# Reordering the hand-over from attention pipeline to MLP, with a different PSUM bank for the first projection half and new staging buffers for the fc2 weights

A Trainium2 kernel in raw Bass, reviewed for correctness before it was run.

## The reference

~~~python
import numpy as np
import jax
import jax.numpy as jnp
def _softmax(x, axis=-1):
    return jax.nn.softmax(x, axis=axis)
def _gelu(x):
    return jax.nn.gelu(x, approximate=True)
def _silu(x):
    return jax.nn.silu(x)
def _sigmoid(x):
    return jax.nn.sigmoid(x)
def _layernorm(x, axis=-1, eps=1e-05):
    m = jnp.mean(x, axis=axis, keepdims=True)
    v = jnp.var(x, axis=axis, keepdims=True)
    return (x - m) / jnp.sqrt(v + eps)
def _scatter_add(tgt, idx, src, axis=0):
    return tgt.at[idx].add(src)
def _segment_sum(src, seg, n):
    return jax.ops.segment_sum(src, seg, n)
kernel_name = 'mk_xattn_seq_d1_seqx_r2_fdf5a8'
def setup_inputs(seed: int=0):
    np.random.seed(seed)
    _w = jnp.asarray
    def _rec_inputs():
        import jax
        import jax.numpy as jnp
        _rk = jax.random.key(seed)
        x = -0.0002928 + 1 * jax.random.normal(jax.random.fold_in(_rk, 1), (2, 2048, 512), jnp.float32)
        _lenS = 2048 - jax.random.randint(jax.random.fold_in(_rk, 7), (2,), 0, max(1, 2048 // 4) + 1, jnp.int32)
        _lenS2 = 77 - jax.random.randint(jax.random.fold_in(_rk, 8), (2,), 0, max(1, 77 // 4) + 1, jnp.int32)
        _ctx_1024P = jax.random.normal(jax.random.fold_in(_rk, 11), (2, 16, 512), jnp.float32)
        _ctx_1024c = jax.random.dirichlet(jax.random.fold_in(_rk, 511), 0.3 * jnp.ones((16,), jnp.float32), (2, 77))
        _ctx_1024t = jnp.einsum('bsk,bkd->bsd', _ctx_1024c, _ctx_1024P)
        _ctx_1024t = _ctx_1024t * jax.lax.rsqrt(jnp.mean(jnp.square(_ctx_1024t)) + 1e-12) * 0.953939
        ctx_1024 = -1.39393e-06 + 0.999914 * (_ctx_1024t + 0.3 * jax.random.normal(jax.random.fold_in(_rk, 611), (2, 77, 512), jnp.float32))
        _validS = jnp.arange(2048)[None, :] < _lenS[:, None]
        _validS2 = jnp.arange(77)[None, :] < _lenS2[:, None]
        _causal = jnp.tril(jnp.ones((2048, 2048), dtype=bool))
        mask_BxSxS2_bk0 = jnp.logical_not(jnp.broadcast_to(_validS2[:, None, :], (2, 2048, 77)))
        return (x, ctx_1024, mask_BxSxS2_bk0)
    x, ctx_1024, mask_BxSxS2_bk0 = _rec_inputs()
    def _L0_xattn_setup():
        import jax, jax.numpy as jnp
        import numpy as np
        EPS = 1e-05
        def layer_norm(x, w, b):
            mu = jnp.mean(x, axis=-1, keepdims=True)
            var = jnp.var(x, axis=-1, keepdims=True)
            return (x - mu) * jax.lax.rsqrt(var + EPS) * w + b
        key = jax.random.key(seed)
        ks = jax.random.split(key, 12)
        B, N, M, C = (2, 1024, 1024, 512)
        H = 16
        hid = 4 * C
        s = lambda d: 1.0 / np.sqrt(d)
        return {'x': jax.random.normal(ks[0], (B, N, C), jnp.float32), 'context': jax.random.normal(ks[1], (B, M, C), jnp.float32), 'xa_mask': jax.random.bernoulli(ks[2], 0.1, (B, N, M)), 'qn_w': jnp.ones((C,), jnp.float32), 'qn_b': jnp.zeros((C,), jnp.float32), 'cn_w': jnp.ones((C,), jnp.float32), 'cn_b': jnp.zeros((C,), jnp.float32), 'n2_w': jnp.ones((C,), jnp.float32), 'n2_b': jnp.zeros((C,), jnp.float32), 'q_w': jax.random.normal(ks[3], (C, C), jnp.float32) * s(C), 'kv_w': jax.random.normal(ks[4], (C, 2 * C), jnp.float32) * s(C), 'proj_w': jax.random.normal(ks[5], (C, C), jnp.float32) * s(C), 'proj_b': jnp.zeros((C,), jnp.float32), 'fc1_w': jax.random.normal(ks[6], (C, hid), jnp.float32) * s(C), 'fc1_b': jnp.zeros((hid,), jnp.float32), 'fc2_w': jax.random.normal(ks[7], (hid, C), jnp.float32) * s(hid), 'fc2_b': jnp.zeros((C,), jnp.float32)}
    _L0_xattn_all = _L0_xattn_setup()
    _L0_xattn_in = {k: v for k, v in _L0_xattn_all.items() if k in ('qn_w', 'qn_b', 'cn_w', 'cn_b', 'n2_w', 'n2_b', 'q_w', 'kv_w', 'proj_w', 'proj_b', 'fc1_w', 'fc1_b', 'fc2_w', 'fc2_b')}
    del _L0_xattn_all
    return {'x': x, 'ctx_1024': ctx_1024, 'mask_BxSxS2_bk0': mask_BxSxS2_bk0, 'L0_xattn_qn_w': _L0_xattn_in['qn_w'], 'L0_xattn_qn_b': _L0_xattn_in['qn_b'], 'L0_xattn_cn_w': _L0_xattn_in['cn_w'], 'L0_xattn_cn_b': _L0_xattn_in['cn_b'], 'L0_xattn_n2_w': _L0_xattn_in['n2_w'], 'L0_xattn_n2_b': _L0_xattn_in['n2_b'], 'L0_xattn_q_w': _L0_xattn_in['q_w'], 'L0_xattn_kv_w': _L0_xattn_in['kv_w'], 'L0_xattn_proj_w': _L0_xattn_in['proj_w'], 'L0_xattn_proj_b': _L0_xattn_in['proj_b'], 'L0_xattn_fc1_w': _L0_xattn_in['fc1_w'], 'L0_xattn_fc1_b': _L0_xattn_in['fc1_b'], 'L0_xattn_fc2_w': _L0_xattn_in['fc2_w'], 'L0_xattn_fc2_b': _L0_xattn_in['fc2_b']}
def reference(x, ctx_1024, mask_BxSxS2_bk0, L0_xattn_qn_w, L0_xattn_qn_b, L0_xattn_cn_w, L0_xattn_cn_b, L0_xattn_n2_w, L0_xattn_n2_b, L0_xattn_q_w, L0_xattn_kv_w, L0_xattn_proj_w, L0_xattn_proj_b, L0_xattn_fc1_w, L0_xattn_fc1_b, L0_xattn_fc2_w, L0_xattn_fc2_b):
    import jax
    import jax.numpy as jnp
    def _L0_xattn_ref(x, context, xa_mask, qn_w, qn_b, cn_w, cn_b, n2_w, n2_b, q_w, kv_w, proj_w, proj_b, fc1_w, fc1_b, fc2_w, fc2_b):
        import jax, jax.numpy as jnp
        import numpy as np
        EPS = 1e-05
        def layer_norm(x, w, b):
            mu = jnp.mean(x, axis=-1, keepdims=True)
            var = jnp.var(x, axis=-1, keepdims=True)
            return (x - mu) * jax.lax.rsqrt(var + EPS) * w + b
        B, N, C = x.shape
        M = context.shape[1]
        H = 16
        D = C // H
        scale = D ** (-0.5)
        xq = layer_norm(x, qn_w, qn_b)
        ctx = layer_norm(context, cn_w, cn_b)
        q = (xq @ q_w).reshape(B, N, H, D)
        kv = (ctx @ kv_w).reshape(B, M, 2, H, D)
        k, v = (kv[:, :, 0], kv[:, :, 1])
        attn = jnp.einsum('bnhd,bmhd->bhnm', q, k) * scale
        neg = -jnp.finfo(attn.dtype).max
        attn = jnp.where(xa_mask[:, None, :, :], neg, attn)
        attn = jax.nn.softmax(attn, axis=-1)
        out = jnp.einsum('bhnm,bmhd->bnhd', attn, v).reshape(B, N, C)
        out = out @ proj_w + proj_b
        x = x + out
        h = layer_norm(x, n2_w, n2_b)
        h = jax.nn.gelu(h @ fc1_w + fc1_b, approximate=False) @ fc2_w + fc2_b
        return x + h
    x = _L0_xattn_ref(x, ctx_1024, mask_BxSxS2_bk0, L0_xattn_qn_w, L0_xattn_qn_b, L0_xattn_cn_w, L0_xattn_cn_b, L0_xattn_n2_w, L0_xattn_n2_b, L0_xattn_q_w, L0_xattn_kv_w, L0_xattn_proj_w, L0_xattn_proj_b, L0_xattn_fc1_w, L0_xattn_fc1_b, L0_xattn_fc2_w, L0_xattn_fc2_b)
    return x
_drawn_inputs = setup_inputs
def setup_inputs(seed=0):
    import zlib
    import numpy as np
    out = dict(_drawn_inputs(seed))
    spreads = {'L0_xattn_qn_w': (1.0, 0.2),
     'L0_xattn_qn_b': (0.0, 0.401),
     'L0_xattn_cn_w': (1.0, 0.2),
     'L0_xattn_cn_b': (0.0, 0.1),
     'L0_xattn_n2_w': (1.0, 0.2),
     'L0_xattn_n2_b': (0.0, 0.1),
     'L0_xattn_proj_b': (0.0, 0.1),
     'L0_xattn_fc1_b': (0.0, 0.1),
     'L0_xattn_fc2_b': (0.0, 0.1)}
    factors = {}
    for name, (base, spread) in spreads.items():
        noise = np.random.default_rng([zlib.crc32(name.encode()), seed]).standard_normal(out[name].shape)
        drawn = base * np.exp(spread * noise) if base else spread * noise
        out[name] = jnp.asarray(drawn.astype(out[name].dtype))
    for name, factor in factors.items():
        out[name] = (out[name] * factor).astype(out[name].dtype)
    return out
~~~

## The kernel before

This version passed the check below.

Parts that the change does not touch are left out, as marked.

~~~python
import concourse.bass as bass
from concourse import mybir
F32 = mybir.dt.float32
F32R = mybir.dt.float32r
U8 = mybir.dt.uint8
ALU = mybir.AluOpType
ACT = mybir.ActivationFunctionType
AX = mybir.AxisListType
P = 128
EPS = 1e-5
FLT_MAX = 3.4028234663852886e38
HI, LO = 0, 1
PRODUCTS = ((HI, HI), (LO, HI), (HI, LO))
class Unit:
    def __init__(self, q, u):
        self.q, self.u = q, u
    def plus(self, d):
        return Unit(self.q + (self.u + d) // 2, (self.u + d) % 2)
    def slot(self):
        return (self.q % 2) * 2 + self.u
class Count:
    def __init__(self, nc, name, per, start=0):
        self.sem, self.per, self.start = nc.alloc_semaphore(name), per, start
# ... lines 24 to 30 left out
class Tally:
    def __init__(self, nc, name, per):
        self.sem, self.per = nc.alloc_semaphore(name), per
# ... lines 34 to 38 left out
def build_block(nc, x, ctx, mask, qn_w, qn_b, cn_w, cn_b, n2_w, n2_b, q_w, kv_w, proj_w, proj_b,
                fc1_w, fc1_b, fc2_w, fc2_b, out):
    B, N, C = x.shape
    M = ctx.shape[1]
    HID = fc1_w.shape[1]
    H = 16
    D = C // H
    SCALE = D ** -0.5
    KT = C // P
    HG = P // D
    GM = HG * M
    UT = 2
    UN = UT * P
    NU = B * N // UN
    START = [min(i * P, 2 * GM - P) for i in range(-(-2 * GM // P))]
    CHUNKS = [[i for i, r in enumerate(START) if r < GM], [i for i, r in enumerate(START) if r + P > GM]]
    NEW = [CHUNKS[0], [i for i in CHUNKS[1] if i not in CHUNKS[0]]]
    NC = len(CHUNKS[0])
    NP = 2 * NC + len(NEW[1])
    assert len(CHUNKS[1]) == NC and NEW[1] == list(range(NC, len(START))) and KT == 4
    SB = 512
    TB = 2 * SB
    BT = TB // P
    NB = B * N // TB
    JT = HID // P
    SETS = JT // 2
# ... lines 65 to 67 left out
    x2_dram = nc.dram_tensor("x2_scratch", [B * N, C], F32, kind="Internal").ap()
# ... lines 69 to 73 left out
    w1_scr = nc.dram_tensor("w1_scratch", [SETS, P, 7 * 4 * P], F32, kind="Internal").ap()
    w2_scr = nc.dram_tensor("w2_scratch", [SETS, P, 4 * C], F32, kind="Internal").ap()
# ... lines 76 to 101 left out
    PT = [at(f"PT{s}", [P, NP, UN], F32R) for s in "hl"]
# ... lines 103 to 161 left out
    bank = [nc.alloc_psum_tensor(f"bank{i}", [P, 512], F32) for i in range(8)]
    bA, bS, bT, bV = bank[0:2], bank[2:4], bank[4:6], bank[6:8]
    bY, bX = bank[6:8], bank[4]
    def sem(name):
        return nc.alloc_semaphore(name)
# ... lines 167 to 199 left out
    t_proj = count("t_proj", UT, 1)
    v_res = count("v_res", UT, 2)
    t_xT = count("t_xT", UT)
    a_xT = count("a_xT", UT)
# ... lines 204 to 208 left out
    p_rstd = count("p_rstd", 1)
    v_xhat = count("v_xhat", UT)
    p_projb = count("p_projb", UT)
    p_neg = count("p_neg", 1)
    counts1 = [v_scores, t_probT, v_probT, t_av, t_proj, v_res, t_q, v_q]
    d_w1 = [sem("d_w1_0"), sem("d_w1_1")]
    d_w2 = [sem("d_w2_0"), sem("d_w2_1")]
    d_w1st = [sem("d_w1st0"), sem("d_w1st1")]
    d_w2st = [sem("d_w2st0"), sem("d_w2st1")]
    d_w1raw, d_w2raw, d_fc2b = sem("d_w1raw"), sem("d_w2raw"), sem("d_fc2b")
    d_h = [sem("d_h0"), sem("d_h1")]
    d_acc = [sem(f"d_acc{t}") for t in range(BT)]
    d_out = [sem(f"d_out{t}") for t in range(BT)]
    def tally(name, per):
        return Tally(nc, name, per)
    p_sum, a_w1, v_w1 = tally("p_sum", 4 * SETS), tally("a_w1", 4 * SETS), tally("v_w1", 4 * SETS)
    a_w2, p_w2 = tally("a_w2", SETS), tally("p_w2", SETS)
    v_hbn, v_hmv, v_hve = tally("v_hbn", BT), tally("v_hmv", BT), tally("v_hve", BT)
    p_hrs, v_hhat, t_hT, a_raw = tally("p_hrs", BT), tally("v_hhat", BT), tally("t_hT", BT), tally("a_raw", BT)
    p_T, a_hop, v_hop = tally("p_T", 4), tally("a_hop", 7), tally("v_hop", 7)
    t_M = tally("t_M", 7 * SETS)
    a_cp, v_c = tally("a_cp", SETS), tally("v_c", 7 * SETS)
# ... lines 231 to 241 left out
    LOOP = (0, NU - 4 - BT)
# ... lines 243 to 256 left out
    TILES = {1: (0, 1), 2: (2,), 3: (3, 4), 4: (5,), 5: (6, 7)}
    C_S4, C_S3, C_S2, C_S1, C_A11, C_A12, C_A22 = range(7)
    GROUPS = ((slice(C_A11, C_A22), w1raw[:, 0, :, :]), (slice(C_A22, 7), w1raw[:, 1, 1:2, :]),
              (slice(C_S1, C_A11), sums[:, C_S1:C_A11, :]), (slice(0, C_S1), sums[:, 0:C_S1, :]))
    FIRST, SECOND = slice(0, SB), slice(SB, TB)
    B11, B12, B21, B22 = raw[:, 0:2, FIRST], raw[:, 0:2, SECOND], raw[:, 2:4, FIRST], raw[:, 2:4, SECOND]
    T3 = B12
    HOPS = (B11, B21, T1[:, :, :], T2[:, :, :], T3, B22, T4[:, :, :])
    HOP_T = (None, None, 0, 2, 1, None, 3)
    M1, M2, M5, M6, M7, M3, M4 = range(7)
    MULS = ((C_A11, bank[0]), (C_A12, bank[1]), (C_S1, bank[2]), (C_S2, bank[3]), (C_S3, bank[5]), (C_S4, bank[0]),
            (C_A22, bank[1]))
    C11, U2, U3, U4, C12, C22, C21 = range(7)
    ADDS = ((0, M2, 1), (1, M6, 1), (2, M7, 1), (1, M5, 1), (1, M3, 1), (3, M5, 2), (2, M4, 2))
    GS = ((0, C11, 0, FIRST), (1, C12, 0, SECOND), (3, C22, 1, SECOND), (2, C21, 1, FIRST))
    def y_of(b, s, n):
        return T2[:, 0, :] if isinstance(b, int) and b == 0 and s == 0 and n == 3 else ybuf[n][:, :]
    def w2_in(s):
        return T1 if s == 0 else w2raw
    def bias2(b):
        return T2[:, 1, :] if isinstance(b, int) and b == 0 else fc2b[:, :]
    def w1_slot(s):
        return (s + 1) % 2
    def load_count(block, s):
        return (block - 1) * (16 * SETS // 2) + 16 * (s // 2 + 1)
    PLACES = []
    for odd in range(2):
        for n, i in enumerate(CHUNKS[odd]):
            for h in range(HG):
                head0, own0 = odd * GM + h * M, START[i - 1] + P if i else 0
                r0, r1 = max(head0, own0), min(head0 + M, START[i] + P)
                if r0 < r1:
                    PLACES.append((odd, n, h, r0, r1))
    def s_bank(i, prep):
        return bS[i % 2] if prep is None else (bS + bT)[i % 4]
    def slot(g_, i):
        return (g_ // 2 * len(START) + i) % NP
    def new_slots(g_):
        i, n = slot(g_, NEW[g_ % 2][0]), len(NEW[g_ % 2])
        assert i + n <= NP
        return slice(i, i + n), n
    last_unit = static(NU - 1)
    last_even = static(NU - 2)
    def key_block(part, h2, h):
        v = kbd[part][h * D:(h + 1) * D, :, 2 * h2:2 * h2 + 2, h * M:(h + 1) * M]
# ... lines 302 to 307 left out
    def sync_program(sp):
# ... lines 309 to 343 left out
        def step(k, more=True):
            v_res.wait(sp, k, UT - 1)
            sp.dma_start(x2_units[k.u][:, bass.ds(k.q, 1), :, :],
                         xr[:, bass.ds(k.slot(), 1), :, :]).then_inc(d_x2st, 16)
            if more:
                sp.wait_ge(d_x2st, k.q * 32 + (k.u * 16 + 16))
                load_x(k.plus(4))
                load_mask(k.plus(4))
        def load_h(block, t):
            t_hT.wait(sp, block, t - 2)
            sp.dma_start(hring[t % 2][:, :].unsqueeze(1),
                         x2_tiles[:, bass.ds(block, 1), t, :]).then_inc(d_h[t % 2], 16)
        def load_w1raw(s):
            if s > 0:
                v_w1.wait(sp, 0, 4 * s - 3)
                p_sum.wait(sp, 0, 4 * s - 1)
            for half in range(2):
                sp.dma_start(w1raw[:, half, :, :].rearrange("p a (k n) -> p (a k) n", n=P),
                             fc1_v[s + half * SETS]).then_inc(d_w1raw, 16)
        def load_w2raw(s):
            if s == 0:
                v_hop.wait(sp, 0, 2)
                p_T.wait(sp, 0, 2)
            elif s == 1:
                sp.wait_ge(d_x2st, 16 * NU)
            else:
                p_w2.wait(sp, 0, s - 1)
            for half in range(2):
                sp.dma_start(w2_in(s)[:, half, :], fc2_v[s + half * SETS]).then_inc(d_w2raw, 16)
        def store_w1(s):
            v_w1.wait(sp, 0, 4 * s + 3)
            sp.dma_start(w1_scr[s], f32(w1r[:, w1_slot(s), :, :, :]).rearrange("p c d n -> p (c d n)")).then_inc(
                d_w1st[w1_slot(s)], 16)
        def store_w2(s):
            p_w2.wait(sp, 0, s)
            sp.dma_start(w2_scr[s], f32(w2r[:, s % 2, :, :, :]).rearrange("p j d n -> p (j d n)")).then_inc(d_w2st[s % 2], 16)
        def load_w1(block, s):
            t_M.wait(sp, block, 7 * (s - 2) + 6)
# ... lines 382 to 386 left out
        def load_acc(block, t):
            sp.dma_start(acc[t][:, :].unsqueeze(1), x2_tiles[:, bass.ds(block, 1), t, :]).then_inc(d_acc[t], 16)
        def store_out(block, t):
            v_acc.wait(sp, block, BT * (SETS - 1) + t)
            sp.dma_start(out_tiles[:, bass.ds(block, 1), t, :], acc[t][:, :].unsqueeze(1)).then_inc(d_out[t], 16)
        def load_fc2b(b):
            sp.dma_start(bias2(b), fc2_b.rearrange("(a c) -> a c", a=1).to_broadcast([P, C])).then_inc(d_fc2b, 16)
        units(0, 2, sp, step)
        load_w1raw(0)
        for n in range(2, NU - 1):
            if 0 <= n - LOOP[1] + 1 < BT:
                load_h(0, n - LOOP[1] + 1)
            step(static(n), more=n + 4 < NU)
        load_w1raw(1)
        load_w2raw(0)
        v_hop.wait(sp, 0, 3)
        p_T.wait(sp, 0, 3)
        load_fc2b(0)
        store_w1(0)
        t_proj.wait(sp, last_unit, UT - 1)
        p_projb.wait(sp, last_unit, UT - 1)
        for t in range(BT):
            load_acc(0, t)
        step(last_unit, more=False)
        def block(b, before, first=False, last=False):
            for s in range(SETS):
                if first and s == 0:
                    load_w1raw(2)
                    load_w2raw(1)
                    load_fc2b(1)
                    store_w1(1)
                if not last and s == 0:
                    load_h(b + 1, 0)
                    load_h(b + 1, 1)
                if not first and s == 0:
                    for t in range(BT + 2):
                        if t < BT:
                            store_out(before, t)
                        if t >= 2:
                            sp.wait_ge(d_out[t - 2], b * 16)
                            load_acc(b, t - 2)
                    load_w1(b, 2)
                if first:
# ... lines 430 to 433 left out
                    store_w2(s)
                if not last:
                    for t in TILES.get(s, ()):
                        if t + 2 < BT:
# ... lines 438 to 462 left out
    def gpsimd_program(pool):
# ... lines 464 to 472 left out
        def may_negate(n):
            pool.wait_ge(d_mask[n.u], n.q * 16 + 16)
            v_scores.wait(pool, n.plus(-2), UT * KT - 1)
        def negative(n):
            pool.tensor_scalar(negm[:, n.u, :, :], mask_in[:, n.u, :, :], -FLT_MAX, 1.0, ALU.mult,
                               ALU.mult).then_inc(p_neg.sem, 1)
        def step(k, back=False, scores=False, front=False, norm=False, prep=None,
                 norm2=None, held=None, tail=None):
            def add_projb(n, t):
                v = xr[:, bass.ds(n.slot(), 1), t, :]
                pool.tensor_tensor(v, v, projb[:, :].unsqueeze(1), ALU.add).then_inc(p_projb.sem, 1)
            def x_rstd():
                n = k.plus(3)
                v_veps.wait(pool, n, 0)
                v_xhat.wait(pool, n.plus(-1), UT - 1)
                power(rstd[:, :], veps[:, :], P).then_inc(p_rstd.sem, 1)
            def less_max(t):
# ... lines 490 to 505 left out
            if prep == "q":
                v_xhat.wait(pool, k.plus(2), UT - 1)
                zero_values(0)
                zero_values(1)
# ... lines 510 to 513 left out
            if prep == "scores":
                may_negate(k.plus(2))
                negative(k.plus(2))
                x_rstd()
                v_max.wait(pool, k.plus(1), 1)
                less_max(1).then_inc(p_less.sem, 1)
                probs(0)
# ... lines 521 to 523 left out
            if front:
                may_negate(k.plus(2))
            if back and tail != 2:
                add_projb(k, 0)
            if front:
                negative(k.plus(2))
            if back and tail != 2:
                add_projb(k, 1)
            if norm2 is not None:
                h_rstd(0, norm2)
            if norm:
                x_rstd()
            if tail == -2:
                w1_sums(0)
            if tail == -1:
                hop_T(0, (0, 1))
            if tail == 0:
                hop_T(0, (2, 3))
            if tail == 1:
                add_projb(last_unit, 0)
                add_projb(last_unit, 1)
            if scores:
                v_max.wait(pool, k.plus(1), 1)
                less_max(1).then_inc(p_less.sem, 1)
            if scores:
                for t in range(UT):
# ... lines 550 to 555 left out
        def w1_sums(s):
            pool.wait_ge(d_w1raw, 32 * (s + 1))
            v_w1.wait(pool, 0, 4 * s - 1)
            a11, a12, a21, a22 = (w1raw[:, i, j:j + 1, :] for i in range(2) for j in range(2))
# ... lines 560 to 567 left out
        def hop_T(b, which):
            if 0 in which:
                a_raw.wait(pool, b, BT - 1)
                v_hop.wait(pool, b, -1)
                a_hop.wait(pool, b, -1)
                pool.tensor_tensor(T1[:, :, :], B12, B11, ALU.subtract).then_inc(p_T.sem, 1)
            if 1 in which:
                pool.tensor_tensor(T3, B22, B12, ALU.subtract).then_inc(p_T.sem, 1)
            if 2 in which:
                p_T.wait(pool, b, 0)
                pool.tensor_tensor(T2[:, :, :], B22, T1[:, :, :], ALU.subtract).then_inc(p_T.sem, 1)
            if 3 in which:
                p_T.wait(pool, b, 2)
                pool.tensor_tensor(T4[:, :, :], B21, T2[:, :, :], ALU.subtract).then_inc(p_T.sem, 1)
        def w2_lo(s):
            a_w2.wait(pool, 0, s)
            pool.tensor_tensor(w2r[:, s % 2, :, LO, :], w2_in(s)[:, :, :], f32(w2r[:, s % 2, :, HI, :]),
                               ALU.subtract).then_inc(p_w2.sem, 1)
        def acc_bias(b, t):
            pool.wait_ge(d_acc[t], b * 16 + 16)
            pool.tensor_tensor(acc[t][:, :], acc[t][:, :], bias2(b), ALU.add).then_inc(p_acc.sem, 1)
        pipeline(pool, step)
        def block(b, before, first=False, last=False):
            for s in range(SETS):
                if not last and s == SETS - 2:
# ... lines 593 to 597 left out
                if s == 0:
                    pool.wait_ge(d_fc2b, 16 if first else 32)
                    for t in range(BT):
                        acc_bias(b, t)
# ... lines 602 to 605 left out
    def scalar_program(act):
# ... lines 607 to 619 left out
        def wp_hi(k):
            if k == 0:
                act.wait_ge(d_pw, 16)
            act.activation(wp[HI][:, k, :], praw[:, k, :], ACT.Copy).then_inc(a_wp, 1)
        def values_hi(b):
            act.wait_ge(t_vals, b + 1)
# ... lines 626 to 635 left out
        def wq_hi(k):
            act.wait_ge(d_qk[k], 16)
            act.activation(wq[HI][:, k, :], qraw[:, k, :], ACT.Copy, scale=wscale[:, k:k + 1]).then_inc(a_wq, 1)
        def step(k, back=False, scores=False, front=False, norm=False, prep=None,
                 norm2=None, held=None, tail=None):
            b, s, f = k, k.plus(1), k.plus(2)
            def x_hi(t):
                t_xT.wait(act, f, t)
                t_q.wait(act, f.plus(-1), UT - 1)
                act.activation(xT[HI][:, :, t * P:(t + 1) * P], bA[t][:, :].rearrange("p (k n) -> p k n", k=KT),
                               ACT.Copy).then_inc(a_xT.sem, 1)
# ... lines 647 to 652 left out
            def prob_hi(g_):
                for t in range(UT):
                    i = g_ * UT + t
                    if i == 0:
                        t_av.wait(act, b.plus(-1), KT - 1)
                    if i == (KT - 1) * UT:
                        t_av.wait(act, b, 0)
# ... lines 660 to 664 left out
            def av_hi(g_):
                if g_ == 0:
                    t_proj.wait(act, b.plus(-1), UT - 1)
                t_av.wait(act, b, g_)
                act.activation(aT[HI][:, g_, :], bV[g_ % 2][:, 0:UN], ACT.Copy).then_inc(a_av.sem, 1)
            def exps(t, lo, hi):
                if lo == 0:
# ... lines 672 to 775 left out
        def w1_hi(s, i):
            place, v = GROUPS[i]
            if i == 0:
                act.wait_ge(d_w1raw, 32 * (s + 1))
                if s == 0:
                    act.wait_ge(d_x2st, 16 * (NU - 2))
                elif s == 1:
                    t_probT.wait(act, last_even, KT * UT - 1)
                    t_av.wait(act, last_even, KT - 1)
                else:
                    t_M.wait(act, 0, 7 * (s - 2) + 6)
                    act.wait_ge(d_w1st[w1_slot(s)], 16 * (s // 2))
            if i == 2:
                p_sum.wait(act, 0, 4 * s)
            if i == 3:
                p_sum.wait(act, 0, 4 * s + 3)
                if s == 0:
                    t_av.wait(act, last_even, KT - 1)
            act.activation(w1r[:, w1_slot(s), place, HI, :], v, ACT.Copy).then_inc(a_w1.sem, 1)
        def w2_hi(s):
            act.wait_ge(d_w2raw, 32 * (s + 1))
            if s >= 2:
                t_fc2.wait(act, 0, BT * (s - 1) - 1)
                act.wait_ge(d_w2st[s % 2], 16 * (s // 2))
            act.activation(w2r[:, s % 2, :, HI, :], w2_in(s)[:, :, :], ACT.Copy).then_inc(a_w2.sem, 1)
        def h_raw(b, t):
            t_hT.wait(act, b, t)
            if t == 0:
                v_hop.wait(act, b, -1)
            bank_ = bA[0] if isinstance(b, int) and b == 0 else bX
            for k in range(KT):
                i = act.activation(raw[:, k, t * P:(t + 1) * P], bank_[:, k * P:(k + 1) * P], ACT.Identity,
                                   bias=cols[:, N2B + k:N2B + k + 1], scale=cols[:, N2W + k:N2W + k + 1])
            i.then_inc(a_raw.sem, 1)
        def hop_hi(b, i):
            if i == 0:
                a_raw.wait(act, b, BT - 1)
            if HOP_T[i] is not None:
                p_T.wait(act, b, HOP_T[i])
            if isinstance(b, int) and b == 0:
                if i == 0:
# ... lines 817 to 819 left out
                if i == 6:
                    v_scores.wait(act, last_unit, UT * KT - 1)
            else:
                t_M.wait(act, b, i - 7)
# ... lines 824 to 828 left out
        def gelu(b, s, i):
# ... lines 830 to 836 left out
            a_gelu.wait(act, b, 4 * s + i)
            act.activation(gT[s % 2][:, half, HI, v], y, ACT.Copy).then_inc(a_ghi.sem, 1)
        pipeline(act, step)
        def block(b, before, first=False, last=False):
            for s in range(SETS):
                refill = not last and s == SETS - 1
# ... lines 843 to 872 left out
    def vector_program(dve):
# ... lines 874 to 923 left out
        def proj_weights(tiles):
            for k in tiles:
                dve.wait_ge(a_wp, k + 1)
                dve.tensor_tensor(wp[LO][:, k, :], praw[:, k, :], f32(wp[HI][:, k, :]), ALU.subtract).then_inc(v_wp, 1)
        def step(k, back=False, scores=False, front=False, norm=False, prep=None,
                 norm2=None, held=None, tail=None):
            b, s, f, n = k, k.plus(1), k.plus(2), k.plus(3)
            def masked(t, g_):
                i = t * KT + g_
                if i == 0:
                    p_neg.wait(dve, s, 0)
                    t_probT.wait(dve, s.plus(-2), KT * UT - 1)
                t_scores.wait(dve, s, i)
                dve.tensor_tensor(S[s.u][:, t, g_ * GM:(g_ + 1) * GM].rearrange("p (h m) -> p h m", h=HG),
                                  s_bank(i, prep)[:, 0:GM].rearrange("p (h m) -> p h m", h=HG),
                                  negm[:, s.u, t, :].unsqueeze(1).to_broadcast([P, HG, M]),
                                  ALU.add).then_inc(v_scores.sem, 1)
            def maximum(t):
                v_scores.wait(dve, s, (t + 1) * KT - 1)
                dve.tensor_reduce(nmax[:, s.u, t, :], S[s.u][:, t, :].rearrange("p (h m) -> p h m", h=H), AX.X,
                                  ALU.max, negate=True).then_inc(v_max.sem, 1)
# ... lines 945 to 964 left out
            def av_lo(g_):
                a_av.wait(dve, b, g_)
                dve.tensor_tensor(aT[LO][:, g_, :], bV[g_ % 2][:, 0:UN], f32(aT[HI][:, g_, :]),
                                  ALU.subtract).then_inc(v_av.sem, 1)
            def exp_sum():
                a_exp.wait(dve, s, 1)
# ... lines 971 to 988 left out
            def normed():
                p_rstd.wait(dve, n, 0)
                for t in range(UT):
                    t_xT.wait(dve, n.plus(-1), t)
                    dve.tensor_scalar(xhat[:, t:t + 1, :], xr[:, bass.ds(n.slot(), 1), t, :], mv[:, t, 0:1],
                                      rstd[:, t:t + 1], ALU.subtract, ALU.mult).then_inc(v_xhat.sem, 1)
            def residual(t):
                t_proj.wait(dve, b, t)
                p_projb.wait(dve, b, t)
                v = xr[:, bass.ds(b.slot(), 1), t, :]
                dve.tensor_tensor(v, bV[t][:, :].unsqueeze(1), v, ALU.add).then_inc(v_res.sem, 1)
            if prep == "rows":
                ctx_stats()
                ctx_variance()
                columns()
                stats((0,))
                ctx_normed()
                stats((1,))
                v_bn.wait(dve, n, UT - 1)
                variance()
                return
            if prep == "q":
                ctxT_half()
                n = f
                normed()
                n = k.plus(3)
                wq_lo(0)
                wq_lo(1)
# ... lines 1017 to 1089 left out
            if tail == 2:
                hop_lo(0, 3)
            if norm and prep is None:
                variance()
            if back:
# ... lines 1095 to 1100 left out
            if back:
                av_lo(1)
                prob_lo(3)
            if norm and prep is None:
                normed()
            if scores and prep is None and tail != 1:
                maximum(1)
            if norm2 is not None:
                h_normed(0, norm2)
            if back:
                av_lo(2)
            if tail == 2:
                y_add(0, 0, U2)
                hop_lo(0, 4)
            if front:
                q_lo(1)
            if back:
                av_lo(3)
            if scores and prep is None:
                recip(0)
            if scores and prep is None:
                exp_sum()
                recip(1)
            if tail == 1:
                hop_lo(0, 0)
                w1_lo(0, 0)
                hop_lo(0, 1)
            if tail == 2:
                w1_lo(1, 0)
                w1_lo(1, 1)
                hop_lo(0, 5)
            if back:
                residual(0)
            if tail == 2:
                hop_lo(0, 6)
                w1_lo(1, 2)
                w1_lo(1, 3)
            if back:
                residual(1)
            if tail == 1:
                w1_lo(0, 1)
                w1_lo(0, 2)
                hop_lo(0, 2)
        def w1_lo(s, i):
            place, v = GROUPS[i]
            a_w1.wait(dve, 0, 4 * s + i)
            dve.tensor_tensor(w1r[:, w1_slot(s), place, LO, :], v, f32(w1r[:, w1_slot(s), place, HI, :]),
                              ALU.subtract).then_inc(v_w1.sem, 1)
        def hop_lo(b, i):
            a_hop.wait(dve, b, i)
            dve.tensor_tensor(hop[i][:, LO, :, :], HOPS[i], f32(hop[i][:, HI, :, :]), ALU.subtract).then_inc(v_hop.sem, 1)
        def h_stats(b, t):
            dve.wait_ge(d_h[t % 2], b * (16 * BT // 2) + (16 * (t // 2) + 16))
# ... lines 1154 to 1162 left out
        def y_add(b, s, i):
# ... lines 1164 to 1169 left out
            if isinstance(b, int) and b == 0 and s == 1 and i == C22:
                dve.wait_ge(d_x2st, 16 * NU)
            dve.tensor_tensor(y_of(b, s, n), MULS[m][1][:, :], y_of(b, s, other), ALU.add).then_inc(v_c.sem, 1)
        def g_lo(b, s, i):
            n, _, half, v = GS[i]
            a_ghi.wait(dve, b, 4 * s + i)
# ... lines 1176 to 1183 left out
        def block(b, before, first=False, last=False):
# ... lines 1185 to 1189 left out
            for s in range(SETS):
# ... lines 1191 to 1199 left out
                if not last and s == SETS - 1:
# ... lines 1201 to 1210 left out
                    add(s, 1)
                    hop_lo(b + 1, 3)
                    add(s, 2)
                    add(s, 3)
                    add(s, 4)
                    g_lo(b, s, 0)
                    add(s, 5)
                    g_lo(b, s, 1)
                    g_lo(b, s, 2)
                    add(s, 6)
                    g_lo(b, s, 3)
                    add(s, 7)
                    hop_lo(b + 1, 4)
                    hop_lo(b + 1, 5)
                    continue
                if len(tiles) > 0:
                    h_stats(b + 1, tiles[0])
                    v_hbn.wait(dve, b + 1, tiles[0])
                if made:
                    w1_lo(s + 1, 0)
                    w1_lo(s + 1, 1)
                if not (first and s == 0):
                    y_add(b, s, U2)
                if len(tiles) > 0:
                    h_variance(b + 1, tiles[0])
                y_add(b, s, U3)
                y_add(b, s, U4)
                y_add(b, s, C12)
                y_add(b, s, C22)
                y_add(b, s, C21)
                add(s, 0)
                g_lo(b, s, 0)
                add(s, 1)
                if len(tiles) > 0:
                    h_normed(b + 1, tiles[0])
                add(s, 2)
                g_lo(b, s, 1)
                add(s, 3)
                if len(tiles) > 1:
                    h_stats(b + 1, tiles[1])
                    v_hbn.wait(dve, b + 1, tiles[1])
                add(s, 4)
                if len(tiles) > 1:
                    h_variance(b + 1, tiles[1])
                if made:
                    w1_lo(s + 1, 2)
                add(s, 5)
                if made:
                    w1_lo(s + 1, 3)
                add(s, 6)
                if len(tiles) > 1:
                    h_normed(b + 1, tiles[1])
                add(s, 7)
                if last and s == SETS - 1:
                    g_lo(b, s, 2)
                    g_lo(b, s, 3)
            if last:
                for t in range(BT):
                    acc_add(b, SETS - 1, t)
        blocks(dve, block)
    def tensor_program(pe):
        pe.wait_ge(p_ident, 2)
        def busy(n):
            for _ in range(n):
                pe.matmul(bank[6][:, 0:P], ident[:, :], ident[:, :], start=True, stop=True)
# ... lines 1276 to 1316 left out
        def step(k, back=False, scores=False, front=False, norm=False, prep=None,
                 norm2=None, held=None, tail=None):
            b, s, f = k, k.plus(1), k.plus(2)
            def score(t, g_):
                i = t * KT + g_
                if prep is None and i == 0:
                    v_q.wait(pe, s, UT - 1)
                if prep is not None and i in (0, 2):
                    v_q.wait(pe, s, i // 2)
                v_scores.wait(pe, s, i - (2 if prep is None else 4))
                for n, (w, d) in enumerate(PRODUCTS):
                    mm = pe.matmul(s_bank(i, prep)[:, 0:GM], qT[d][:, g_, t * P:(t + 1) * P], kbd[w][:, s.u, g_, :],
                                   start=(n == 0), stop=(n == 2))
                mm.then_inc(t_scores.sem, 1)
            def x_T(t):
                v_xhat.wait(pe, f, t)
                v_q.wait(pe, f.plus(-1), t)
                if t == 0 and held is not None:
                    a_raw.wait(pe, 0, held)
                for c in range(KT):
                    mm = pe.transpose(bA[t][:, c * P:(c + 1) * P], xhat[:, t, c * P:(c + 1) * P], ident[:, :])
                mm.then_inc(t_xT.sem, 1)
            def q(m):
                if m == 0:
                    v_xT.wait(pe, f, UT - 1)
                n = 0
                for c in range(KT):
                    for w, d in PRODUCTS:
                        mm = pe.matmul(bA[m // 2][:, (m % 2) * UN:(m % 2 + 1) * UN], wq[w][:, c, m * P:(m + 1) * P],
                                       xT[d][:, c, :], start=(n == 0), stop=(n == 3 * KT - 1))
                        n += 1
                if m % 2:
                    mm.then_inc(t_q.sem, 1)
            def prob_T1(g_, t):
                i = g_ * UT + t
# ... lines 1352 to 1354 left out
                for n, c in enumerate(NEW[g_ % 2]):
                    r = g_ // 2 * 2 * GM + START[c]
                    mm = pe.transpose(bT[i % 2][:, n * P:(n + 1) * P], S[b.u][:, t, r:r + P], ident[:, :])
                mm.then_inc(t_probT.sem, 1)
            def prob_T(g_):
                for t in range(UT):
                    prob_T1(g_, t)
            def av(g_):
                if g_ == 0:
                    pe.wait_ge(d_vbd[b.u], 16 * len(PLACES))
                v_probT.wait(pe, b, g_ * UT + UT - 1)
                if g_ < 2:
                    v_res.wait(pe, b.plus(-1), g_)
                else:
                    v_av.wait(pe, b, g_ - 2)
                n = 0
                for c, i in enumerate(CHUNKS[g_ % 2]):
                    for w, d in PRODUCTS:
                        mm = pe.matmul(bV[g_ % 2][:, 0:UN], vbd[b.u][:, w, g_ * NC + c, :], PT[d][:, slot(g_, i), :],
                                       start=(n == 0), stop=(n == 3 * NC - 1))
                        n += 1
                mm.then_inc(t_av.sem, 1)
            def proj(t):
                n = 0
                for c in range(KT):
                    if t == 0 and c in (0, KT - 1):
                        v_av.wait(pe, b, KT - 2 + (c > 0))
                    for w, d in PRODUCTS:
                        mm = pe.matmul(bV[t][:, :], aT[d][:, c, t * P:(t + 1) * P], wp[w][:, c, :],
                                       start=(n == 0), stop=(n == 3 * KT - 1))
                        n += 1
                mm.then_inc(t_proj.sem, 1)
            if prep == "rows":
                return
            if prep == "q":
                ctx_T()
                q_bias(0)
                keys(0)
# ... lines 1393 to 1470 left out
        def mul(b, s, i, first=False):
            if s == 0:
                v_hop.wait(pe, b, i)
            if first:
                v_w1.wait(pe, 0, 4 * s + (0, 0, 2, 3, 3, 3, 3)[i])
            elif i == M1:
                pe.wait_ge(d_w1[w1_slot(s)], load_count(b, s))
            if first and s == 0:
                if i == M1:
                    v_q.wait(pe, last_unit, 0)
                elif i == M2:
                    v_q.wait(pe, last_unit, 1)
                elif i == M5:
                    v_scores.wait(pe, last_unit, UT * KT - 1)
                elif i == M7:
                    v_probT.wait(pe, last_unit, KT * UT - 1)
            if i == M1:
                v_c.wait(pe, b, 7 * (s - 1) + C12)
            elif i == M2:
                v_c.wait(pe, b, 7 * (s - 1) + C21)
            elif i == M5:
                v_c.wait(pe, b, 7 * (s - 1) + C22)
            elif i == M6:
                v_c.wait(pe, b, 7 * (s - 1) + U2)
            elif i == M7:
                v_c.wait(pe, b, 7 * (s - 1) + U3)
            elif i == M3:
                a_cp.wait(pe, b, s)
            else:
                v_c.wait(pe, b, 7 * s + C11)
            c, bank_ = MULS[i]
            for kk in range(2):
                for n, (w, d) in enumerate(PRODUCTS):
                    mm = pe.matmul(bank_[:, :], w1r[:, w1_slot(s), c, w, kk * P:(kk + 1) * P], hop[i][:, d, kk, :],
                                   start=(kk == 0 and n == 0), stop=(kk == 1 and n == 2))
            mm.then_inc(t_M.sem, 1)
        def h_T(b, t):
            v_hhat.wait(pe, b, t)
            a_raw.wait(pe, b, t - 1)
            bank_ = bA[0] if isinstance(b, int) and b == 0 else bX
            for c in range(KT):
                mm = pe.transpose(bank_[:, c * P:(c + 1) * P], hring[t % 2][:, c * P:(c + 1) * P], ident[:, :])
            mm.then_inc(t_hT.sem, 1)
        def w2_ready(b, s, first):
            if first:
                p_w2.wait(pe, 0, s)
            else:
                pe.wait_ge(d_w2[s % 2], load_count(b, s))
        def fc2(b, s, t, first=False):
# ... lines 1520 to 1523 left out
            if first and s == 0 and t == 0:
                v_res.wait(pe, last_unit, UT - 1)
            v_acc.wait(pe, b, BT * s + t - 2)
            n = 0
            for j in range(2):
                for w, d in PRODUCTS:
                    mm = pe.matmul(bY[t % 2][:, :], gT[s % 2][:, j, d, t * P:(t + 1) * P], w2r[:, s % 2, j, w, :],
                                   start=(n == 0), stop=(n == 5))
                    n += 1
            mm.then_inc(t_fc2.sem, 1)
        pipeline(pe, step)
        def block(b, before, first=False, last=False):
            def out(s, t):
                if s > 0:
# ... lines 1538 to 1564 left out
INPUTS = ["x", "ctx_1024", "mask_BxSxS2_bk0"] + [
    f"L0_xattn_{n}" for n in ("qn_w", "qn_b", "cn_w", "cn_b", "n2_w", "n2_b", "q_w", "kv_w", "proj_w", "proj_b",
                              "fc1_w", "fc1_b", "fc2_w", "fc2_b")]
def kernel(**inputs):
# ... lines 1569 to 1573 left out
    for name in INPUTS:
        a = np.ascontiguousarray(inputs[name])
        arrays[f"in_{name}"] = a
        args.append(nc.dram_tensor(f"in_{name}", a.shape, mybir.dt.from_np(a.dtype), kind="ExternalInput").ap())
    args.append(nc.dram_tensor("out_0", inputs["x"].shape, F32, kind="ExternalOutput").ap())
# ... lines 1579 to 1581 left out
~~~

## The change

The change removes stalls between units and at the seam between the attention pipeline and the blocked MLP. While a step still computes scores, the first projection half accumulates in `bS[1]`, so the next unit's `av(0)` need not wait for the residual. The second fc2 weight set is staged in the idle `T4` and the completion semaphores are split by parity, so that load no longer waits for every x2 store. Several loads and low-part subtractions also move to points where their engine would otherwise idle.

~~~diff
--- before.py
+++ after.py
@@ -214,9 +214,10 @@
     d_w1 = [sem("d_w1_0"), sem("d_w1_1")]
     d_w2 = [sem("d_w2_0"), sem("d_w2_1")]
     d_w1st = [sem("d_w1st0"), sem("d_w1st1")]
     d_w2st = [sem("d_w2st0"), sem("d_w2st1")]
-    d_w1raw, d_w2raw, d_fc2b = sem("d_w1raw"), sem("d_w2raw"), sem("d_fc2b")
+    d_w1raw, d_fc2b = sem("d_w1raw"), sem("d_fc2b")
+    d_w2raw = [sem("d_w2raw0"), sem("d_w2raw1")]
     d_h = [sem("d_h0"), sem("d_h1")]
     d_acc = [sem(f"d_acc{t}") for t in range(BT)]
     d_out = [sem(f"d_out{t}") for t in range(BT)]
     def tally(name, per):
@@ -271,9 +272,9 @@
     GS = ((0, C11, 0, FIRST), (1, C12, 0, SECOND), (3, C22, 1, SECOND), (2, C21, 1, FIRST))
     def y_of(b, s, n):
         return T2[:, 0, :] if isinstance(b, int) and b == 0 and s == 0 and n == 3 else ybuf[n][:, :]
     def w2_in(s):
-        return T1 if s == 0 else w2raw
+        return (T1, T4)[s] if s < 2 else w2raw
     def bias2(b):
         return T2[:, 1, :] if isinstance(b, int) and b == 0 else fc2b[:, :]
     def w1_slot(s):
         return (s + 1) % 2
@@ -288,8 +289,10 @@
                 if r0 < r1:
                     PLACES.append((odd, n, h, r0, r1))
     def s_bank(i, prep):
         return bS[i % 2] if prep is None else (bS + bT)[i % 4]
+    def proj_bank(t, scores):
+        return bS[1] if t == 0 and scores else bV[t]
     def slot(g_, i):
         return (g_ // 2 * len(START) + i) % NP
     def new_slots(g_):
         i, n = slot(g_, NEW[g_ % 2][0]), len(NEW[g_ % 2])
@@ -364,13 +367,17 @@
             if s == 0:
                 v_hop.wait(sp, 0, 2)
                 p_T.wait(sp, 0, 2)
             elif s == 1:
+                v_hop.wait(sp, 0, 6)
+                p_T.wait(sp, 0, 3)
+            elif s == 2:
                 sp.wait_ge(d_x2st, 16 * NU)
+                p_w2.wait(sp, 0, s - 2)
             else:
                 p_w2.wait(sp, 0, s - 1)
             for half in range(2):
-                sp.dma_start(w2_in(s)[:, half, :], fc2_v[s + half * SETS]).then_inc(d_w2raw, 16)
+                sp.dma_start(w2_in(s)[:, half, :], fc2_v[s + half * SETS]).then_inc(d_w2raw[s % 2], 16)
         def store_w1(s):
             v_w1.wait(sp, 0, 4 * s + 3)
             sp.dma_start(w1_scr[s], f32(w1r[:, w1_slot(s), :, :, :]).rearrange("p c d n -> p (c d n)")).then_inc(
                 d_w1st[w1_slot(s)], 16)
@@ -396,8 +403,10 @@
         for n in range(2, NU - 1):
             if 0 <= n - LOOP[1] + 1 < BT:
                 load_h(0, n - LOOP[1] + 1)
             step(static(n), more=n + 4 < NU)
+        load_h(1, 0)
+        load_h(1, 1)
         load_w1raw(1)
         load_w2raw(0)
         v_hop.wait(sp, 0, 3)
         p_T.wait(sp, 0, 3)
@@ -412,11 +421,12 @@
             for s in range(SETS):
                 if first and s == 0:
                     load_w1raw(2)
                     load_w2raw(1)
+                    store_w1(1)
+                    sp.wait_ge(d_x2st, 16 * NU)
                     load_fc2b(1)
-                    store_w1(1)
-                if not last and s == 0:
+                if not (first or last) and s == 0:
                     load_h(b + 1, 0)
                     load_h(b + 1, 1)
                 if not first and s == 0:
                     for t in range(BT + 2):
@@ -530,14 +540,14 @@
             if back and tail != 2:
                 add_projb(k, 1)
             if norm2 is not None:
                 h_rstd(0, norm2)
-            if norm:
-                x_rstd()
             if tail == -2:
                 w1_sums(0)
             if tail == -1:
                 hop_T(0, (0, 1))
+            if norm:
+                x_rstd()
             if tail == 0:
                 hop_T(0, (2, 3))
             if tail == 1:
                 add_projb(last_unit, 0)
@@ -792,9 +802,9 @@
                 if s == 0:
                     t_av.wait(act, last_even, KT - 1)
             act.activation(w1r[:, w1_slot(s), place, HI, :], v, ACT.Copy).then_inc(a_w1.sem, 1)
         def w2_hi(s):
-            act.wait_ge(d_w2raw, 32 * (s + 1))
+            act.wait_ge(d_w2raw[s % 2], 32 * (s // 2 + 1))
             if s >= 2:
                 t_fc2.wait(act, 0, BT * (s - 1) - 1)
                 act.wait_ge(d_w2st[s % 2], 16 * (s // 2))
             act.activation(w2r[:, s % 2, :, HI, :], w2_in(s)[:, :, :], ACT.Copy).then_inc(a_w2.sem, 1)
@@ -995,9 +1005,9 @@
             def residual(t):
                 t_proj.wait(dve, b, t)
                 p_projb.wait(dve, b, t)
                 v = xr[:, bass.ds(b.slot(), 1), t, :]
-                dve.tensor_tensor(v, bV[t][:, :].unsqueeze(1), v, ALU.add).then_inc(v_res.sem, 1)
+                dve.tensor_tensor(v, proj_bank(t, scores)[:, :].unsqueeze(1), v, ALU.add).then_inc(v_res.sem, 1)
             if prep == "rows":
                 ctx_stats()
                 ctx_variance()
                 columns()
@@ -1106,10 +1116,14 @@
             if scores and prep is None and tail != 1:
                 maximum(1)
             if norm2 is not None:
                 h_normed(0, norm2)
+            if tail == 1:
+                w1_lo(0, 0)
             if back:
                 av_lo(2)
+            if tail == 1:
+                hop_lo(0, 0)
             if tail == 2:
                 y_add(0, 0, U2)
                 hop_lo(0, 4)
             if front:
@@ -1121,10 +1135,8 @@
             if scores and prep is None:
                 exp_sum()
                 recip(1)
             if tail == 1:
-                hop_lo(0, 0)
-                w1_lo(0, 0)
                 hop_lo(0, 1)
             if tail == 2:
                 w1_lo(1, 0)
                 w1_lo(1, 1)
@@ -1225,9 +1237,9 @@
                     continue
                 if len(tiles) > 0:
                     h_stats(b + 1, tiles[0])
                     v_hbn.wait(dve, b + 1, tiles[0])
-                if made:
+                if made and s < SETS - 2:
                     w1_lo(s + 1, 0)
                     w1_lo(s + 1, 1)
                 if not (first and s == 0):
                     y_add(b, s, U2)
@@ -1248,9 +1260,16 @@
                 add(s, 3)
                 if len(tiles) > 1:
                     h_stats(b + 1, tiles[1])
                     v_hbn.wait(dve, b + 1, tiles[1])
+                if last and s == SETS - 1:
+                    g_lo(b, s, 2)
                 add(s, 4)
+                if last and s == SETS - 1:
+                    g_lo(b, s, 3)
+                if made and s == SETS - 2:
+                    w1_lo(s + 1, 0)
+                    w1_lo(s + 1, 1)
                 if len(tiles) > 1:
                     h_variance(b + 1, tiles[1])
                 if made:
                     w1_lo(s + 1, 2)
@@ -1260,11 +1279,8 @@
                 add(s, 6)
                 if len(tiles) > 1:
                     h_normed(b + 1, tiles[1])
                 add(s, 7)
-                if last and s == SETS - 1:
-                    g_lo(b, s, 2)
-                    g_lo(b, s, 3)
             if last:
                 for t in range(BT):
                     acc_add(b, SETS - 1, t)
         blocks(dve, block)
@@ -1323,8 +1339,10 @@
                     v_q.wait(pe, s, UT - 1)
                 if prep is not None and i in (0, 2):
                     v_q.wait(pe, s, i // 2)
                 v_scores.wait(pe, s, i - (2 if prep is None else 4))
+                if prep is None and i == 1:
+                    v_res.wait(pe, k.plus(-1), 0)
                 for n, (w, d) in enumerate(PRODUCTS):
                     mm = pe.matmul(s_bank(i, prep)[:, 0:GM], qT[d][:, g_, t * P:(t + 1) * P], kbd[w][:, s.u, g_, :],
                                    start=(n == 0), stop=(n == 2))
                 mm.then_inc(t_scores.sem, 1)
@@ -1362,11 +1380,11 @@
             def av(g_):
                 if g_ == 0:
                     pe.wait_ge(d_vbd[b.u], 16 * len(PLACES))
                 v_probT.wait(pe, b, g_ * UT + UT - 1)
-                if g_ < 2:
-                    v_res.wait(pe, b.plus(-1), g_)
-                else:
+                if g_ == 1:
+                    v_res.wait(pe, b.plus(-1), 1)
+                elif g_ > 1:
                     v_av.wait(pe, b, g_ - 2)
                 n = 0
                 for c, i in enumerate(CHUNKS[g_ % 2]):
                     for w, d in PRODUCTS:
@@ -1375,13 +1393,17 @@
                         n += 1
                 mm.then_inc(t_av.sem, 1)
             def proj(t):
                 n = 0
+                if t == 0 and scores:
+                    v_scores.wait(pe, s, UT * KT - 1)
+                elif t == 0:
+                    v_av.wait(pe, b, KT - 2)
                 for c in range(KT):
-                    if t == 0 and c in (0, KT - 1):
-                        v_av.wait(pe, b, KT - 2 + (c > 0))
+                    if t == 0:
+                        v_av.wait(pe, b, c)
                     for w, d in PRODUCTS:
-                        mm = pe.matmul(bV[t][:, :], aT[d][:, c, t * P:(t + 1) * P], wp[w][:, c, :],
+                        mm = pe.matmul(proj_bank(t, scores)[:, :], aT[d][:, c, t * P:(t + 1) * P], wp[w][:, c, :],
                                        start=(n == 0), stop=(n == 3 * KT - 1))
                         n += 1
                 mm.then_inc(t_proj.sem, 1)
             if prep == "rows":
@@ -1481,8 +1503,10 @@
                 elif i == M2:
                     v_q.wait(pe, last_unit, 1)
                 elif i == M5:
                     v_scores.wait(pe, last_unit, UT * KT - 1)
+                elif i == M6:
+                    v_res.wait(pe, last_even, 0)
                 elif i == M7:
                     v_probT.wait(pe, last_unit, KT * UT - 1)
             if i == M1:
                 v_c.wait(pe, b, 7 * (s - 1) + C12)
~~~

## The check

The check is the build for the chip, then a run in the instruction-level simulator with its race detector on. The run must end, and the outputs must be finite and agree with the reference within bounds. The ways it can end:

A. it passes
B. a data race: two accesses to the same memory (SBUF, PSUM or DRAM) that nothing orders, a PSUM bank conflict among them
C. a semaphore race: a wait that different increments can meet, or an increment or clear that is not ordered with a wait and can change what the wait sees
D. deadlock or hang: instructions wait on each other for ever, whether the build finds the cycle, the simulator stops, or the run times out
E. NaN or inf turns up in an output or on the way
F. wrong values: finite, but they differ from the reference by more than the check allows
G. a read of memory that was never written or still holds another tile's data, or an access out of bounds
H. the build refuses the kernel: no space, an operand or instruction that the hardware rules do not allow, or a check of the builder such as low-precision accumulation
I. the chip stops the program with an error

## The review, before the run

Sizes: NU=16, UT=2, KT=4, BT=8, SETS=8. `bS` is banks 2 and 3, `bV` is banks 6 and 7.

**Bank 3 (`proj_bank`).**
- Before `proj(0)` writes it, PE waits `v_scores.wait(pe, s, UT * KT - 1)`, which covers the last odd score read by `masked`.
- The reader is `residual(0)`. The next writer is score i=1 of the following step, which now waits `v_res.wait(pe, k.plus(-1), 0)`. For unit 0 that is the same expression the old `av(0)` used, so it introduces no new negative target.
- After unit 14, the next writer of bank 3 is M6. It waits `v_res.wait(pe, last_even, 0)`.
- The new score wait could deadlock only if `proj(0)` preceded score(1,3) on PE. On VectorE, `maximum(1)`, which waits for score 7, precedes `av_lo(2)`. In the tail 1 step it lies in the earlier, hidden part. The old `proj(0)` already waited for `av_lo(2)`, so the scores come first.

**Bank 6.**
- `av(0)` drops its residual wait. Its predecessor in the bank is `av(2)` of the previous unit, and PE passed `v_av.wait(pe, b, c)` for c=0..3 inside that unit's `proj(0)`. `v_av` follows `a_av`, so the ScalarE read is covered too.
- Unit 15 has `scores` false, so `proj(0)` returns to `bV[0]` after `v_av(b, 2)`. `fc2` then waits `v_res(last_unit, 1)`.
- Bank 7 keeps `v_res(b-1, 1)` for `av(1)` and `v_av(b, 3)` before `proj(1)`.

**`T4` as fc2 staging.**
- The load waits v_hop 7 and p_T 4, so both readers of hop 6 are done.
- `w2_lo(1)` waits `a_w2`, which follows the ScalarE read. `hop_T` for block 1 rewrites `T4` later, behind its `a_raw` wait for block 1's last tile, which comes after PE's `p_w2` wait for set 1.
- `T4` has the shape of `T1`, [P, 2, 512].

**`w2raw` and its semaphores.**
- Set 2 is the first user of `w2raw`. It keeps `sp.wait_ge(d_x2st, 16 * NU)`.
- Set 2 also waits p_w2 1, so the wait for 32 on `d_w2raw[0]` was consumed before the next 32 start. Set 3 waits p_w2 3, which does the same for `d_w2raw[1]`.
- Targets are 32, 64, 96, 128 per parity, two DMAs of 16 each.
- `w2_hi(1)` loses its implied wait for all x2 stores. Sync still passes `v_res(last_unit, 1)` before issuing that load. Only an overlap of `w2r` slot 1 with `xr` slots 2 and 3 would hurt. `w2raw`, `fc2b` and `ybuf[3]` (4+2+2 KiB) carry the explicit store waits and would fill those 8 KiB exactly. This is an inference, since the layout is hidden.
- `load_fc2b(1)` has its own explicit wait, and its earlier waits remain.

**Early `load_h(1, 0)` and `load_h(1, 1)`.**
- They wait t_hT 7 and 8, so both `hring` slots are free.
- They read rows of unit 8. Sync has already waited through the store of unit 11.
- The `if not (first or last)` guard prevents a second load.

**GpSimd order.** `x_rstd` now follows `hop_T(0, (0, 1))`, which needs a_raw tile 7. `normed` already waits `t_xT`, whose transpose waits for `held`, so no new cycle appears. `w1_sums(0)` shows only the raw load and a trivial `v_w1` wait; part of its body is hidden.

**VectorE order.**
- `w1_lo(0, 0)` and `hop_lo(0, 0)` now precede `av_lo(2)` and `av_lo(3)` respectively. Their ScalarE producers can at worst sit behind `av_hi(3)`. That needs `av(3)`, which needs `av_lo(1)` and `prob_lo(3)` from VectorE, both already done.
- The 224 target on `d_x2st` stays unambiguous, because unit 14's store follows `residual(1)`, which comes after this point.
- `g_lo(7, 2)` and `g_lo(7, 3)` of the last block need C22 and C21, produced earlier in the same iteration. Their `gT` slot was released by the `fc2` of set 5.

**Least trusted place.** `w1_lo(7, 0)` now follows `add(6, 4)`. If PE issued M1 of set 7 before the `fc2` feeding that add, the two would deadlock, and the PE loop is hidden. M5 already needed `w1_lo(s + 1, 2)`, after `add(s, 4)`. The early position also served `load_w1raw(s + 2)`, which does not exist for s=6. M1 very likely opens iteration 7.

**Numerics.** Operands and accumulation order are unchanged. One more semaphore is used, and every matmul still fits one bank.

Chances: A 86%, B 5%, C 1%, D 5%, E 0.5%, F 1%, G 0.5%, H 1%, I 0%.

Forecast: A

## The result

The version passed the check. It also gave the right result on a Trainium2 chip.

## An earlier try

An earlier version of this change failed with a semaphore race:

~~~text
SemaphoreRace: SP (I-310) increments semaphore 184:d_w2raw from 32 to 48 and is not ordered after Activation (I-2304)'s wait for it >= 32, which can be met by SP (I-285) (incremented it to 16), SP (I-286) (incremented it to 32) and also by SP (I-286) (incremented it to 32) and this update: on hardware the wait may pass after either.
~~~

From that version to this one:

~~~diff
--- before.py
+++ after.py
@@ -209,19 +209,20 @@
     p_rstd = count("p_rstd", 1)
     v_xhat = count("v_xhat", UT)
     p_projb = count("p_projb", UT)
     p_neg = count("p_neg", 1)
     counts1 = [v_scores, t_probT, v_probT, t_av, t_proj, v_res, t_q, v_q]
     d_w1 = [sem("d_w1_0"), sem("d_w1_1")]
     d_w2 = [sem("d_w2_0"), sem("d_w2_1")]
     d_w1st = [sem("d_w1st0"), sem("d_w1st1")]
     d_w2st = [sem("d_w2st0"), sem("d_w2st1")]
-    d_w1raw, d_w2raw, d_fc2b = sem("d_w1raw"), sem("d_w2raw"), sem("d_fc2b")
+    d_w1raw, d_fc2b = sem("d_w1raw"), sem("d_fc2b")
+    d_w2raw = [sem("d_w2raw0"), sem("d_w2raw1")]
     d_h = [sem("d_h0"), sem("d_h1")]
     d_acc = [sem(f"d_acc{t}") for t in range(BT)]
     d_out = [sem(f"d_out{t}") for t in range(BT)]
     def tally(name, per):
         return Tally(nc, name, per)
     p_sum, a_w1, v_w1 = tally("p_sum", 4 * SETS), tally("a_w1", 4 * SETS), tally("v_w1", 4 * SETS)
     a_w2, p_w2 = tally("a_w2", SETS), tally("p_w2", SETS)
     v_hbn, v_hmv, v_hve = tally("v_hbn", BT), tally("v_hmv", BT), tally("v_hve", BT)
     p_hrs, v_hhat, t_hT, a_raw = tally("p_hrs", BT), tally("v_hhat", BT), tally("t_hT", BT), tally("a_raw", BT)
@@ -365,22 +366,23 @@
         def load_w2raw(s):
             if s == 0:
                 v_hop.wait(sp, 0, 2)
                 p_T.wait(sp, 0, 2)
             elif s == 1:
                 v_hop.wait(sp, 0, 6)
                 p_T.wait(sp, 0, 3)
             elif s == 2:
                 sp.wait_ge(d_x2st, 16 * NU)
+                p_w2.wait(sp, 0, s - 2)
             else:
                 p_w2.wait(sp, 0, s - 1)
             for half in range(2):
-                sp.dma_start(w2_in(s)[:, half, :], fc2_v[s + half * SETS]).then_inc(d_w2raw, 16)
+                sp.dma_start(w2_in(s)[:, half, :], fc2_v[s + half * SETS]).then_inc(d_w2raw[s % 2], 16)
         def store_w1(s):
             v_w1.wait(sp, 0, 4 * s + 3)
             sp.dma_start(w1_scr[s], f32(w1r[:, w1_slot(s), :, :, :]).rearrange("p c d n -> p (c d n)")).then_inc(
                 d_w1st[w1_slot(s)], 16)
         def store_w2(s):
             p_w2.wait(sp, 0, s)
             sp.dma_start(w2_scr[s], f32(w2r[:, s % 2, :, :, :]).rearrange("p j d n -> p (j d n)")).then_inc(d_w2st[s % 2], 16)
         def load_w1(block, s):
             t_M.wait(sp, block, 7 * (s - 2) + 6)
@@ -795,19 +797,19 @@
                     act.wait_ge(d_w1st[w1_slot(s)], 16 * (s // 2))
             if i == 2:
                 p_sum.wait(act, 0, 4 * s)
             if i == 3:
                 p_sum.wait(act, 0, 4 * s + 3)
                 if s == 0:
                     t_av.wait(act, last_even, KT - 1)
             act.activation(w1r[:, w1_slot(s), place, HI, :], v, ACT.Copy).then_inc(a_w1.sem, 1)
         def w2_hi(s):
-            act.wait_ge(d_w2raw, 32 * (s + 1))
+            act.wait_ge(d_w2raw[s % 2], 32 * (s // 2 + 1))
             if s >= 2:
                 t_fc2.wait(act, 0, BT * (s - 1) - 1)
                 act.wait_ge(d_w2st[s % 2], 16 * (s // 2))
             act.activation(w2r[:, s % 2, :, HI, :], w2_in(s)[:, :, :], ACT.Copy).then_inc(a_w2.sem, 1)
         def h_raw(b, t):
             t_hT.wait(act, b, t)
             if t == 0:
                 v_hop.wait(act, b, -1)
             bank_ = bA[0] if isinstance(b, int) and b == 0 else bX
~~~

## Which parts matter

Each of these was run through the same check:

- the change without its part at lines 1327 to 1485 (from `for n, (w, d) in enumerate(PRODUCTS):`) of the kernel before: read memory that it had not written, or went out of bounds ("RuntimeError: Attempt to read data for psum tensor bank3 (id: 4) accessed memory that's partially uninitialized")

## Why

The change rests on two hand-overs, and each has a run that bears on it.

**fc2 weight semaphores.** An earlier try kept a single `d_w2raw` and failed: SP's increment "from 32 to 48" was not ordered after ScalarE's wait for 32. Set 0 contributes two DMAs of 16, which is the 32 that `w2_hi(0)` waits for. The next increment is the first half of set 1. That load now goes into `T4`; its own waits are `v_hop.wait(sp, 0, 6)` and `p_T.wait(sp, 0, 3)`, and by the race report neither these nor anything Sync waited for earlier shows that `w2_hi(0)` has passed its wait.

The passing version differs from that try in two ways. `d_w2raw[s % 2]` gives sets 0 and 1 a semaphore each, so set 1 can be in flight while set 0 is awaited. Set 2 is the next to touch semaphore 0, and it adds `p_w2.wait(sp, 0, s - 2)`, a count of 1. `w2_lo(0)` makes that increment only after `a_w2.wait(pool, 0, s)`, so `w2_hi(0)` has passed. Set 3 waits for p_w2 to reach 3, which does the same for semaphore 1.

Per parity the targets `32 * (s // 2 + 1)` are 32, 64, 96 and 128, two DMAs of 16 each. Splitting without the new set 2 wait was not run. Set 2's other wait, `sp.wait_ge(d_x2st, 16 * NU)`, says nothing directly about `w2_hi(0)`.

The printed lines do not settle why one semaphore was enough before the change. What is shown is that set 1 then waited on `d_x2st` at 256 and that version passed.

**Bank 3 as the first projection half.** `proj_bank(0, scores)` returns `bS[1]`, which is `bank[3]`, while a step still computes scores. PE, which writes, and VectorE, which reads in `residual`, must choose the same bank. Both call `proj_bank(t, scores)` inside `step`.

The run without the tensor-engine part shows the slip. VectorE still read all 512 columns of bank 3, but PE put the projection in bank 6. Scores fill only `0:GM`, and GM = 4 × 77 = 308, so columns 308 to 511 fit the message that bank3 is "partially uninitialized".

Three orderings keep that bank safe:

- Before `proj(0)`, `v_scores.wait(pe, s, UT * KT - 1)` covers `masked` on the last odd score.
- Before the next step's score 1, `v_res.wait(pe, k.plus(-1), 0)` covers `residual(0)`. No other wait in `score` up to that point covers it: `q_lo(1)`, behind `v_q`, precedes `residual(0)` on VectorE. Whether another PE wait comes earlier in the step depends on lines left out.
- Before M6, whose bank is 3, comes `v_res.wait(pe, last_even, 0)`. It may be redundant. M6 also waits for `hop_lo(0, 3)`, printed under `tail == 2`, which appears to be the last unit's step and so follows unit 14's residual on VectorE.

The run removed the PE part as a whole, so none of these waits was tested alone.

**Bank 6.** `av(0)` loses its residual wait because, in the printed part of the step, the last earlier user of `bV[0]` is `av(2)` of the previous unit. PE has passed `v_av.wait(pe, b, c)` for every c in that unit's `proj(0)`. In the last unit `scores` is false, so `proj(0)` writes bank 6, and `v_av.wait(pe, b, KT - 2)` covers the `av(2)` data there. Omitting that branch was not run.

**Early `load_h`.** `t_hT.wait(sp, block, t - 2)` asks for 7 and 8 transposes, so both ring slots are free. The rows lie within unit 8, and Sync has already waited for stores through unit 11.

**Moved VectorE work.** The run ended, so the new positions of `w1_lo`, `hop_lo` and `g_lo` form no cycle.

## On a chip

A simulator pass leaves DMA completion times and engine overlap on silicon open; "PSUM — Partial Sum Buffer" in the Trainium skill says that two engines on one bank and quadrant at the same time raise an error and can return wrong data. Here the version also gave the right result on a Trainium2 chip, which is one observation of that timing.

## The review in hindsight

The forecast was right. Two steps decided it.

On the semaphores, the review wrote "Set 2 also waits p_w2 1, so the wait for 32 on `d_w2raw[0]` was consumed before the next 32 start", and it made the same check for set 3. That is the kind of condition whose violation the earlier try reported, and checking increments against waits per parity tests it.

On bank 3, it named the writer, the reader and the next writer, and gave the waits that hold the writer behind the earlier reader and the next writer behind `residual(0)`, including M6. The run without the tensor-engine part confirms that the bank change on PE and the one on VectorE belong together.

The doubt it kept, M1 of set 7 against `add(6, 4)`, lay in lines left out above. The run closed it.

One small omission: the review did not note that scores fill only 308 of the 512 columns of bank 3. A bank mismatch would therefore appear as a read of unwritten memory, not only as wrong values.

## What to carry to other kernels

When a load is moved earlier, look again at the semaphore it increments: before the new increment can start, every earlier wait on that semaphore must have passed or the issuing engine must be ordered after the completion of the loads which that wait counts, or the load needs a semaphore of its own. The Trainium skill's "DMA: Bandwidth & Descriptors" asks for one semaphore per in-flight slot for the same reason. When a result moves to another PSUM bank, change writer and reader under the same condition, and list that bank's previous readers and next writers through to the last trip. Compare the widths too, because the simulator refuses a read of columns that were never written, while on a chip those columns hold whatever was left there before.
